# A change to a kernel

A Trainium2 kernel in Tile for eight cores. Each change is traced through the code before it is run; then its result is given, and at the end why.

## The reference

~~~python
import numpy as np
import jax
import jax.numpy as jnp
def _softmax(x, axis=-1):
    return jax.nn.softmax(x, axis=axis)
def _gelu(x):
    return jax.nn.gelu(x, approximate=True)
def _silu(x):
    return jax.nn.silu(x)
def _sigmoid(x):
    return jax.nn.sigmoid(x)
def _layernorm(x, axis=-1, eps=1e-5):
    m = jnp.mean(x, axis=axis, keepdims=True)
    v = jnp.var(x, axis=axis, keepdims=True)
    return (x - m) / jnp.sqrt(v + eps)
def _scatter_add(tgt, idx, src, axis=0):
    return tgt.at[idx].add(src)
def _segment_sum(src, seg, n):
    return jax.ops.segment_sum(src, seg, n)
kernel_name = 'mk_adj_preln_d1_adj_512_4799a3'
def setup_float32(seed: int = 0):
    np.random.seed(seed)
    _w = jnp.asarray
    def _rec_inputs():
        import jax
        import jax.numpy as jnp
        _gk = jax.random.key(0)
        x = -0.0002928 + 1 * jax.random.normal(jax.random.fold_in(_gk, 1), (8192, 512), jnp.float32)
        _a = jax.random.bernoulli(jax.random.fold_in(_gk, 2), 0.000488281, (8192, 8192))
        _a = jnp.logical_or(_a, jnp.swapaxes(_a, -1, -2))
        _a = jnp.logical_or(_a, jnp.eye(8192, dtype=bool))
        _af = _a.astype(jnp.float32)
        _af = _af * jax.random.uniform(jax.random.fold_in(_gk, 3), (8192, 8192), jnp.float32, 0.05, 5.41998)
        adj = _af
        return x, adj
    x, adj = _rec_inputs()
    def _L0_gnn_setup():
        import jax, jax.numpy as jnp
        import numpy as np
        N = 8192
        D = 512
        EPS = 1e-12
        key = jax.random.key(0)
        k1, k2 = jax.random.split(key)
        cur = jax.random.normal(k1, (N, D), dtype=jnp.float32)
        incidence_m = jax.random.normal(k2, (N, N), dtype=jnp.float32)
        return {'cur': cur, 'incidence_m': incidence_m}
    _L0_gnn_all = _L0_gnn_setup()
    _L0_gnn_in = {k: v for k, v in _L0_gnn_all.items() if k in ()}
    del _L0_gnn_all
    return {
        "x": x,
        "adj": adj,
    }
def reference_float32(x, adj):
    import jax
    import jax.numpy as jnp
    def _L0_gnn_ref(cur, incidence_m):
        import jax, jax.numpy as jnp
        import numpy as np
        N = 8192
        D = 512
        EPS = 1e-12
        mask = incidence_m > 0
        head = jax.lax.stop_gradient(mask.astype(incidence_m.dtype))
        head = head / jnp.maximum(jnp.sqrt(jnp.sum(head * head, axis=-1, keepdims=True)), EPS)
        inc = incidence_m + head
        edge_fea = inc @ cur
        edge_degree = jnp.sum(inc, axis=-1, keepdims=True)
        return edge_fea / edge_degree
    h = jnp.maximum(_layernorm(x, axis=-1), 0.0)
    x = x + _L0_gnn_ref(h, adj)
    return x
_drawn_inputs = setup_float32
def setup_float32(seed=0):
    import zlib
    import numpy as np
    out = dict(_drawn_inputs(seed))
    spreads = {}
    factors = {}
    for name, (base, spread) in spreads.items():
        noise = np.random.default_rng([zlib.crc32(name.encode()), seed]).standard_normal(out[name].shape)
        drawn = base * np.exp(spread * noise) if base else spread * noise
        out[name] = jnp.asarray(drawn.astype(out[name].dtype))
    for name, factor in factors.items():
        out[name] = (out[name] * factor).astype(out[name].dtype)
    return out
def setup_inputs():
    return {k: jnp.asarray(v).astype(jnp.bfloat16) for k, v in setup_float32(0).items()}
def reference(**inputs):
    out = reference_float32(**{k: v.astype(jnp.float32) for k, v in inputs.items()})
    return jax.tree.map(lambda v: v.astype(jnp.bfloat16), out)
~~~

## The kernel

This version passes the check below.

~~~python
import concourse.bass as bass
from concourse import mybir
AF = mybir.ActivationFunctionType
ALU = mybir.AluOpType
BF = mybir.dt.bfloat16
F16 = mybir.dt.float16
F32 = mybir.dt.float32
U32 = mybir.dt.uint32
ET = mybir.EngineType
GROUPS = [list(range(8))]
NB = 8
def input_shard_spec():
    return {
        "x": (("core_a", "core_b", "hbm"), None),
        "adj": (("core_a", "core_b", "hbm"), None),
    }
def kernel(tc, ins, outs):
    nc = tc.nc
    x, adj, out = ins["x"], ins["adj"], outs[0]
    adj_v = adj[:, :].rearrange("(i m c e) (r q f) -> m e q c i r f", i=4, m=4, c=32, e=2, r=8, q=4)
    out_v = out[:, :].rearrange("(r i m c e) d -> m e i c r d", r=8, i=4, m=4, c=32, e=2)
    x_v = x[:, :].rearrange("(i m c e) d -> m i c e d", i=4, m=4, c=32, e=2)
    with (
        tc.sbuf_pool(name="one", bufs=1) as one,
        tc.sbuf_pool(name="work", bufs=2) as wk,
        tc.psum_pool(name="ps", bufs=2) as pp,
    ):
        nc.scalar.preload_act_table_set("sqrt_and_others")
        xs = one.tile([128, 8, 512], BF, name="xs")
        A, S, SQ, RP, DEG, AT, PS = {}, {}, {}, {}, {}, {}, {}
        tiny = one.tile([128, 1], F32, name="tiny")
        nc.vector.memset(tiny[:], -1.1754944e-38)
        epsc = one.tile([128, 1], F32, name="epsc")
        nc.vector.memset(epsc[:], 1e-5)
        half = one.tile([128, 1], F32, name="half")
        nc.vector.memset(half[:], 4096.0)
        Bq = one.tile([128, 128], BF, name="Bq")
        nc.gpsimd.memset(Bq[:], 1.0)
        for q in range(4):
            v = Bq[32 * q:32 * q + 32, :].rearrange("p (b i) -> p b i", b=4)
            nc.gpsimd.affine_select(out=v, in_=v, compare_op=ALU.is_equal, fill=0.0, base=0,
                                    pattern=[[0, 4], [-1, 32]], channel_multiplier=1)
        sel = one.tile([128, 2, 4], F32, name="sel")
        nc.vector.memset(sel[:], 0.0)
        for q in range(4):
            nc.vector.memset(sel[32 * q:32 * q + 32, :, q:q + 1], 1.0)
        Ht = [one.tile([128, 8, 512], BF, name=f"H{t}") for t in range(8)]
        def load(b, eng):
            if b not in A:
                A[b] = wk.tile([128, 4, 8, 256], BF, name="a", bufs=3)
            for i in range(4):
                for q in range(4):
                    eng.dma_start(out=A[b][32 * q:32 * q + 32, i], in_=adj_v[b // 2, b % 2, q, :, i])
        def flat(b, i):
            return A[b][:, i].rearrange("p r f -> p (r f)")
        def junk():
            return pp.tile([128, 2048], F32, name="junk", bufs=1)
        def sign(b, i, cnt):
            nc.scalar.activation(junk()[:], flat(b, i), AF.Sign, bias=tiny[:], accum_out=cnt[:, i:i + 1])
        def dve_count(b, i, cnt):
            j = wk.tile([128, 2048], BF, name="hd", bufs=3)
            nc.vector.tensor_scalar(out=j[:], in0=flat(b, i), scalar1=0.0, scalar2=0.0, op0=ALU.is_gt, op1=ALU.add,
                                    accum_out=cnt[:, i:i + 1])
            nc.vector.tensor_scalar(out=cnt[:, i:i + 1], in0=cnt[:, i:i + 1], scalar1=2.0, scalar2=-2048.0,
                                    op0=ALU.mult, op1=ALU.add)
        def count_cast(cnt):
            ch = wk.tile([128, 4], F16, name="ch")
            nc.vector.tensor_copy(out=ch[:], in_=cnt[:])
            return ch
        def count_mm(b, ch):
            pc = pp.tile([128, 4], F32, name="pc", bufs=1)
            nc.tensor.matmul(pc[:], Bq[:], ch[:], start=True, stop=True)
            SQ[b] = wk.tile([128, 4], F32, name="sq", bufs=3)
            nc.scalar.activation(SQ[b][:], pc[:], AF.Sqrt, bias=half[:], scale=0.5)
        def recip_s(b):
            S[b] = wk.tile([128, 4], F32, name="s", bufs=3)
            nc.vector.tensor_scalar(out=S[b][:], in0=SQ[b][:], scalar1=1e-12, scalar2=None, op0=ALU.max)
            nc.vector.reciprocal(S[b][:], S[b][:])
        def asum(b, i):
            if i == 0:
                RP[b] = wk.tile([128, 4], F32, name="rp", bufs=3)
            nc.scalar.activation(junk()[:], flat(b, i), AF.Copy, accum_out=RP[b][:, i:i + 1])
        HD = {}
        def p_head(b, m):
            HD[b, m] = hd = wk.tile([128, 4, 8, 64], BF, name="hd", bufs=3)
            for i in range(4):
                nc.vector.tensor_scalar(out=hd[:, i], in0=A[b][:, i, :, 64 * m:64 * m + 64], scalar1=0.0,
                                        scalar2=S[b][:, i:i + 1], op0=ALU.is_gt, op1=ALU.mult)
        def p_add(b, m):
            hd = HD[b, m]
            nc.vector.tensor_tensor(out=hd[:], in0=A[b][:, :, :, 64 * m:64 * m + 64], in1=hd[:], op=ALU.add)
        def p_tr(b, m):
            AT[b, m] = wk.tile([128, 8, 128], U32, name="AT", bufs=9)
            nc.vector.transpose(out=AT[b, m][:].rearrange("p r (i c) -> p i r c", i=4),
                                in_=HD.pop((b, m))[:].bitcast(U32))
        def mm(b, m, e, d0=0, d1=512):
            if m == 0 and e == 0 and (b, d0) not in PS:
                PS[b, d0] = pp.tile([128, 512], F32, name="ps", bufs=2)
            for r in range(8):
                w = AT[b, m][:, r, :].bitcast(BF).rearrange("p (i e) -> p i e", e=2)
                nc.tensor.matmul(PS[b, d0][:, :d1 - d0], w[:, :, e], Ht[2 * m + e][:, r, d0:d1],
                                 start=(m + e + r == 0), stop=(m == 3 and e == 1 and r == 7))
        def deg_prep(b):
            hl2 = wk.tile([128, 2, 4], BF, name="hl2")
            nc.vector.tensor_copy(out=hl2[:, 0, :], in_=RP[b][:])
            nc.vector.tensor_tensor(out=hl2[:, 1, :], in0=RP[b][:], in1=hl2[:, 0, :], op=ALU.subtract)
            return hl2
        def deg_mm(b, hl2):
            pd = pp.tile([128, 2, 4], F32, name="pd", bufs=1)
            nc.tensor.matmul(pd[:].rearrange("p a b -> p (a b)"), Bq[:], hl2[:].rearrange("p a b -> p (a b)"),
                             start=True, stop=True)
            return pd
        def deg_fin(b, pd):
            dj = wk.tile([128, 2, 4], F32, name="dj")
            d1 = wk.tile([128, 1], F32, name="d1")
            deg = wk.tile([128, 1], F32, name="deg")
            nc.vector.tensor_tensor_reduce(out=dj[:, 0, :], in0=SQ[b][:], in1=sel[:, 0, :],
                                           scale=1.0, scalar=0.0, op0=ALU.mult, op1=ALU.add, accum_out=d1[:])
            nc.vector.tensor_tensor_reduce(out=dj[:], in0=pd[:], in1=sel[:],
                                           scale=1.0, scalar=d1[:], op0=ALU.mult, op1=ALU.add, accum_out=deg[:])
            nc.vector.reciprocal(deg[:], deg[:])
            DEG[b] = deg
        def fin(b, d0=0, d1=512):
            n = d1 - d0
            o = wk.tile([128, n], BF, name=f"o{n}")
            nc.vector.scalar_tensor_tensor(out=o[:], in0=PS[b, d0][:, :n], scalar=DEG[b][:], in1=xs[:, b, d0:d1],
                                           op0=ALU.mult, op1=ALU.add)
            recv = wk.tile([128, 8, n], BF, name="recv")
            with tc.collective(replica_groups=GROUPS, sems=1, shared_outs=[recv[:]]) as cc:
                inc = cc.remote_dma_broadcast_einops(recv[:], o[:], remote_sem=cc.sems[0],
                                                     repeat="R p f -> S p R f")
                cc.wait_inc(cc.sems[0], inc, acquire=[recv[:]])
            eng = nc.sync if b >= 6 else nc.gpsimd
            for i in range(4):
                eng.dma_start(out=out_v[b // 2, b % 2, i][:, :, d0:d1], in_=recv[32 * i:32 * i + 32])
        with tc.manual_schedule(engines={ET.PE, ET.DVE, ET.Activation, ET.SP}):
            for m in range(0, 4, 2):
                for i in range(4):
                    nc.sync.dma_start(
                        out=xs[32 * i:32 * i + 32, 2 * m:2 * m + 4, :].rearrange("c (m e) d -> c m (e d)", m=2),
                        in_=x_v[m:m + 2, i].rearrange("m c e d -> c m (e d)"))
            load(0, nc.sync)
            load(1, nc.sync)
            st = one.tile([128, 8, 6], F32, name="st")
            mv = one.tile([128, 8, 2], F32, name="mv")
            rstd = one.tile([128, 8], F32, name="rstd")
            A[2] = wk.tile([128, 4, 8, 256], BF, name="a", bufs=3)
            hl = A[2][:].rearrange("p i (e x r) f -> p (i e) x (r f)", e=2, x=2)[:, :, 0]
            ev = []
            def at(t, f, *args):
                ev.append((t, len(ev), f, args))
            def run():
                for _, _, f, args in sorted(ev, key=lambda v: v[:2]):
                    f(*args)
                ev.clear()
            CNT, HL2 = {}, {}
            def warm(n):
                PS[1, 0] = pp.tile([128, 512], F32, name="ps", bufs=2)
                for _ in range(n):
                    nc.tensor.matmul(PS[1, 0][:], Bq[:], xs[:, 0, :], start=True, stop=True)
            def do_sign(b, i, on_dve=False):
                if i == 0:
                    CNT[b] = wk.tile([128, 4], F32, name="cnt", bufs=3)
                (dve_count if on_dve else sign)(b, i, CNT[b])
            def do_count_cast(b):
                CNT[b] = count_cast(CNT[b])
            def do_count_mm(b):
                count_mm(b, CNT.pop(b))
                recip_s(b)
            def do_count(b):
                do_count_cast(b)
                do_count_mm(b)
            def do_deg_prep(b):
                HL2[b] = deg_prep(b)
            def do_deg(b):
                deg_fin(b, deg_mm(b, HL2.pop(b)))
            def piece(t, b, m):
                at(t, p_head, b, m)
                at(t + 2.2, p_add, b, m)
                at(t + 4.6, p_tr, b, m)
            def piece_now(t, b, m):
                at(t, p_head, b, m)
                at(t + 0.001, p_add, b, m)
                at(t + 0.002, p_tr, b, m)
            for t in range(8):
                nc.vector.bn_stats(out=st[:, t, :], in_=xs[:, t, :])
            for t in range(8):
                nc.vector.bn_aggr(out=mv[:, t, :], in_=st[:, t, :])
            do_sign(0, 0)
            nc.scalar.activation(rstd[:], mv[:, :, 1], AF.Sqrt, bias=epsc[:])
            do_sign(0, 1, True)
            nc.vector.reciprocal(rstd[:], rstd[:])
            for t in range(8):
                nc.vector.tensor_scalar(out=hl[:, t, :], in0=xs[:, t, :], scalar1=mv[:, t, 0:1],
                                        scalar2=rstd[:, t:t + 1], op0=ALU.subtract, op1=ALU.mult)
            with tc.collective(replica_groups=GROUPS, sems=8, shared_outs=[h[:] for h in Ht]) as cc:
                def send(t):
                    nc.vector.tensor_scalar(out=hl[:, t, :], in0=hl[:, t, :], scalar1=0.0, scalar2=None, op0=ALU.max)
                    inc = cc.remote_dma_broadcast_einops(Ht[t][:], hl[:, t, :], remote_sem=cc.sems[t],
                                                         repeat="R p f -> S p R f")
                    cc.wait_inc(cc.sems[t], inc, acquire=[Ht[t][:]])
                at(19, do_sign, 0, 2)
                at(20.5, do_sign, 0, 3, True)
                at(21.5, do_count, 0)
                for i in range(3):
                    at((21.4, 24, 26)[i], do_sign, 1, i)
                at(22.7, p_head, 0, 0)
                at(23.8, send, 0)
                at(24, send, 1)
                at(26.6, do_sign, 1, 3, True)
                at(27.8, do_count_cast, 1)
                at(27.9, p_add, 0, 0)
                at(29.0, p_tr, 0, 0)
                at(29.1, do_count_mm, 1)
                at(34.1, load, 2, nc.sync)
                at(22.5, warm, 15)
                piece_now(30.1, 1, 0)
                for t in range(2, 8):
                    at(27.95 if t < 4 else 34.0, send, t)
                at(30.4, mm, 0, 0, 0)
                at(32.5, mm, 0, 0, 1)
                run()
            for k, (m, b) in enumerate(((1, 0), (1, 1), (2, 0), (2, 1), (3, 0), (3, 1))):
                piece_now(35 + 3.6 * k, b, m)
            for m in range(4):
                for b in range(2):
                    for e in range(2):
                        if m + b > 0:
                            at(30.4 + 8.4 * m + 4.2 * b + 2.1 * e, mm, b, m, e)
            for i in range(4):
                at(32 + 2 * i, asum, 0, i)
                at(40 + 2 * i, asum, 1, i)
                at((48, 50, 52, 58)[i], do_sign, 2, i, i == 3)
                at(60 + 2 * i, do_sign, 3, i)
            at(50, load, 3, nc.sync)
            at(59.6, do_count, 2)
            at(68, do_count, 3)
            for b in range(2):
                at(48 + b, do_deg_prep, b)
                at(62.5 + 0.3 * b, do_deg, b)
            def T(b):
                return 64.2 + 16.8 * (b - 2)
            for b in range(2, NB):
                for m in range(4):
                    if b == 2 and m < 2:
                        piece_now(60 + 3.6 * m, b, m)
                    else:
                        piece(T(b) - 12 + 4.2 * m if b > 2 else 60 + 3.6 * m, b, m)
                    if b < NB - 1:
                        for e in range(2):
                            at(T(b) + 4.2 * m + 2.1 * e, mm, b, m, e)
                    else:
                        for e in range(2):
                            for d in range(2):
                                at(T(b) + 8.4 * d + 2.1 * m + 1.05 * e, mm, b, m, e, 256 * d, 256 * d + 256)
                for i in range(4):
                    at((T(b) + 0.8 if b < NB - 1 else T(b) - 8) + 2 * i, asum, b, i)
                    if b >= 4:
                        at(T(b) - 26 + 2 * i, do_sign, b, i)
                if b >= 4:
                    at(T(b) - 14.5, do_count, b)
                    at(T(b) - 45, load, b, nc.sync)
                at(T(b) + (10 if b < NB - 1 else 1), do_deg_prep, b)
                at(T(b) + (14.6 if b < NB - 1 else 3), do_deg, b)
            for b in range(NB - 1):
                at(T(b + 1) + 0.3 if b > 0 else 63.6, fin, b)
            at(T(NB - 1) + 8.5, fin, NB - 1, 0, 256)
            at(T(NB - 1) + 17, fin, NB - 1, 256, 512)
            run()
~~~

## The check

Each version is built for the chip and then run in the instruction-level simulator with its race detector on. The run must end, and the outputs must be finite and agree with the reference within bounds. A version can fail by a data race, a semaphore race, a deadlock, NaN or inf, wrong values, a read of memory that it has not written, or a refusal by the build. The simulator fills memory that was never written with NaN and refuses most reads of bytes that still belong to an earlier tile. Tile gives a tile its slot at its first write; tiles of one tag take their slots in the order in which the code first writes them, while other ready work may be reordered; a deadlock over slots is found when the kernel is built.

## Change 1, to the kernel above

~~~diff
--- before.py
+++ after.py
@@ -63,43 +63,46 @@
                                     accum_out=cnt[:, i:i + 1])
             nc.vector.tensor_scalar(out=cnt[:, i:i + 1], in0=cnt[:, i:i + 1], scalar1=2.0, scalar2=-2048.0,
                                     op0=ALU.mult, op1=ALU.add)
-        def count_cast(cnt):
+        def count_cast(cnt, i0=0, i1=4):
             ch = wk.tile([128, 4], F16, name="ch")
-            nc.vector.tensor_copy(out=ch[:], in_=cnt[:])
+            nc.vector.tensor_copy(out=ch[:, i0:i1], in_=cnt[:, i0:i1])
             return ch
-        def count_mm(b, ch):
+        def count_mm(b, ch, i0=0, i1=4):
             pc = pp.tile([128, 4], F32, name="pc", bufs=1)
-            nc.tensor.matmul(pc[:], Bq[:], ch[:], start=True, stop=True)
-            SQ[b] = wk.tile([128, 4], F32, name="sq", bufs=3)
-            nc.scalar.activation(SQ[b][:], pc[:], AF.Sqrt, bias=half[:], scale=0.5)
-        def recip_s(b):
-            S[b] = wk.tile([128, 4], F32, name="s", bufs=3)
-            nc.vector.tensor_scalar(out=S[b][:], in0=SQ[b][:], scalar1=1e-12, scalar2=None, op0=ALU.max)
-            nc.vector.reciprocal(S[b][:], S[b][:])
+            nc.tensor.matmul(pc[:, i0:i1], Bq[:], ch[:, i0:i1], start=True, stop=True)
+            if i0 == 0:
+                SQ[b] = wk.tile([128, 4], F32, name="sq", bufs=3)
+            nc.scalar.activation(SQ[b][:, i0:i1], pc[:, i0:i1], AF.Sqrt, bias=half[:], scale=0.5)
+        def recip_s(b, i0=0, i1=4):
+            if i0 == 0:
+                S[b] = wk.tile([128, 4], F32, name="s", bufs=3)
+            nc.vector.tensor_scalar(out=S[b][:, i0:i1], in0=SQ[b][:, i0:i1], scalar1=1e-12, scalar2=None, op0=ALU.max)
+            nc.vector.reciprocal(S[b][:, i0:i1], S[b][:, i0:i1])
         def asum(b, i):
             if i == 0:
                 RP[b] = wk.tile([128, 4], F32, name="rp", bufs=3)
             nc.scalar.activation(junk()[:], flat(b, i), AF.Copy, accum_out=RP[b][:, i:i + 1])
         HD = {}
-        def p_head(b, m):
-            HD[b, m] = hd = wk.tile([128, 4, 8, 64], BF, name="hd", bufs=3)
-            for i in range(4):
-                nc.vector.tensor_scalar(out=hd[:, i], in0=A[b][:, i, :, 64 * m:64 * m + 64], scalar1=0.0,
+        def p_head(b, m, i0=0, i1=4):
+            if (b, m) not in HD:
+                HD[b, m] = wk.tile([128, 4, 8, 64], BF, name="hd", bufs=3)
+            for i in range(i0, i1):
+                nc.vector.tensor_scalar(out=HD[b, m][:, i], in0=A[b][:, i, :, 64 * m:64 * m + 64], scalar1=0.0,
                                         scalar2=S[b][:, i:i + 1], op0=ALU.is_gt, op1=ALU.mult)
-        def p_add(b, m):
-            hd = HD[b, m]
-            nc.vector.tensor_tensor(out=hd[:], in0=A[b][:, :, :, 64 * m:64 * m + 64], in1=hd[:], op=ALU.add)
-        def p_tr(b, m):
-            AT[b, m] = wk.tile([128, 8, 128], U32, name="AT", bufs=9)
-            nc.vector.transpose(out=AT[b, m][:].rearrange("p r (i c) -> p i r c", i=4),
-                                in_=HD.pop((b, m))[:].bitcast(U32))
-        def mm(b, m, e, d0=0, d1=512):
-            if m == 0 and e == 0 and (b, d0) not in PS:
+        def p_add(b, m, i0=0, i1=4):
+            hd = HD[b, m][:, i0:i1]
+            nc.vector.tensor_tensor(out=hd, in0=A[b][:, i0:i1, :, 64 * m:64 * m + 64], in1=hd, op=ALU.add)
+        def p_tr(b, m, i0=0, i1=4):
+            if (b, m) not in AT:
+                AT[b, m] = wk.tile([128, 8, 128], U32, name="AT", bufs=9)
+            nc.vector.transpose(out=AT[b, m][:].rearrange("p r (i c) -> p i r c", i=4)[:, i0:i1],
+                                in_=HD[b, m][:, i0:i1].bitcast(U32))
+        def mm(b, m, e, r, d0=0, d1=512):
+            if m + e + r == 0 and (b, d0) not in PS:
                 PS[b, d0] = pp.tile([128, 512], F32, name="ps", bufs=2)
-            for r in range(8):
-                w = AT[b, m][:, r, :].bitcast(BF).rearrange("p (i e) -> p i e", e=2)
-                nc.tensor.matmul(PS[b, d0][:, :d1 - d0], w[:, :, e], Ht[2 * m + e][:, r, d0:d1],
-                                 start=(m + e + r == 0), stop=(m == 3 and e == 1 and r == 7))
+            w = AT[b, m][:, r, :].bitcast(BF).rearrange("p (i e) -> p i e", e=2)
+            nc.tensor.matmul(PS[b, d0][:, :d1 - d0], w[:, :, e], Ht[2 * m + e][:, r, d0:d1],
+                             start=(m + e + r == 0), stop=(m == 3 and e == 1 and r == 7))
         def deg_prep(b):
             hl2 = wk.tile([128, 2, 4], BF, name="hl2")
             nc.vector.tensor_copy(out=hl2[:, 0, :], in_=RP[b][:])
@@ -162,14 +165,11 @@
                 if i == 0:
                     CNT[b] = wk.tile([128, 4], F32, name="cnt", bufs=3)
                 (dve_count if on_dve else sign)(b, i, CNT[b])
-            def do_count_cast(b):
-                CNT[b] = count_cast(CNT[b])
-            def do_count_mm(b):
-                count_mm(b, CNT.pop(b))
-                recip_s(b)
-            def do_count(b):
-                do_count_cast(b)
-                do_count_mm(b)
+            CH = {}
+            def do_cast(b, i0=0, i1=4):
+                CH[b, i0] = count_cast(CNT[b], i0, i1)
+            def do_cmm(b, i0=0, i1=4):
+                count_mm(b, CH.pop((b, i0)), i0, i1)
             def do_deg_prep(b):
                 HL2[b] = deg_prep(b)
             def do_deg(b):
@@ -201,69 +201,87 @@
                     cc.wait_inc(cc.sems[t], inc, acquire=[Ht[t][:]])
                 at(19, do_sign, 0, 2)
                 at(20.5, do_sign, 0, 3, True)
-                at(21.5, do_count, 0)
+                at(21.5, do_cast, 0)
+                at(21.6, do_cmm, 0)
+                at(22.2, recip_s, 0)
                 for i in range(3):
                     at((21.4, 24, 26)[i], do_sign, 1, i)
                 at(22.7, p_head, 0, 0)
                 at(23.8, send, 0)
                 at(24, send, 1)
+                at(25, p_add, 0, 0)
                 at(26.6, do_sign, 1, 3, True)
-                at(27.8, do_count_cast, 1)
-                at(27.9, p_add, 0, 0)
-                at(29.0, p_tr, 0, 0)
-                at(29.1, do_count_mm, 1)
-                at(34.1, load, 2, nc.sync)
-                at(22.5, warm, 15)
-                piece_now(30.1, 1, 0)
-                for t in range(2, 8):
-                    at(27.95 if t < 4 else 34.0, send, t)
-                at(30.4, mm, 0, 0, 0)
-                at(32.5, mm, 0, 0, 1)
+                at(27.8, do_cast, 1)
+                at(27.9, do_cmm, 1)
+                at(28, p_tr, 0, 0)
+                at(22.5, warm, 14)
+                at(29, recip_s, 1)
+                at(29.1, p_head, 1, 0)
+                at(29.2, send, 2)
+                at(29.3, send, 3)
+                at(29.4, p_add, 1, 0)
+                at(29.5, p_tr, 1, 0)
+                for t in range(4, 8):
+                    at(29.6, send, t)
                 run()
+            at(32, load, 2, nc.sync)
             for k, (m, b) in enumerate(((1, 0), (1, 1), (2, 0), (2, 1), (3, 0), (3, 1))):
-                piece_now(35 + 3.6 * k, b, m)
+                piece_now(34.5 + 3.6 * k, b, m)
+            def mms(t, b, m, e):
+                for r in range(8):
+                    at(t + 0.263 * r, mm, b, m, e, r)
             for m in range(4):
                 for b in range(2):
                     for e in range(2):
-                        if m + b > 0:
-                            at(30.4 + 8.4 * m + 4.2 * b + 2.1 * e, mm, b, m, e)
+                        mms(30.4 + 8.4 * m + 4.2 * b + 2.1 * e, b, m, e)
             for i in range(4):
                 at(32 + 2 * i, asum, 0, i)
                 at(40 + 2 * i, asum, 1, i)
                 at((48, 50, 52, 58)[i], do_sign, 2, i, i == 3)
-                at(60 + 2 * i, do_sign, 3, i)
+                at(59.5 + 2 * i, do_sign, 3, i)
             at(50, load, 3, nc.sync)
-            at(59.6, do_count, 2)
-            at(68, do_count, 3)
+            for i0, i1, t in ((0, 3, 56.5), (3, 4, 59.2)):
+                at(t, do_cast, 2, i0, i1)
+                at(t + 0.1, do_cmm, 2, i0, i1)
+                at(t + 0.9, recip_s, 2, i0, i1)
+            for m in range(3):
+                for f in (p_head, p_add, p_tr):
+                    at(57.5 if m == 0 else 60.2 + m, f, 2, m, 0, 3)
+                    at(60.3 + m, f, 2, m, 3, 4)
             for b in range(2):
                 at(48 + b, do_deg_prep, b)
-                at(62.5 + 0.3 * b, do_deg, b)
+                at(54.1 + 0.3 * b, do_deg, b)
             def T(b):
-                return 64.2 + 16.8 * (b - 2)
+                return 64.0 + 16.8 * (b - 2)
             for b in range(2, NB):
                 for m in range(4):
-                    if b == 2 and m < 2:
-                        piece_now(60 + 3.6 * m, b, m)
-                    else:
-                        piece(T(b) - 12 + 4.2 * m if b > 2 else 60 + 3.6 * m, b, m)
-                    if b < NB - 1:
-                        for e in range(2):
-                            at(T(b) + 4.2 * m + 2.1 * e, mm, b, m, e)
-                    else:
-                        for e in range(2):
+                    if b > 2:
+                        piece(T(b) - 12 + 4.2 * m, b, m)
+                    elif m == 3:
+                        piece_now(T(b) + 5, b, m)
+                    for e in range(2):
+                        if b < NB - 1:
+                            mms(T(b) + 4.2 * m + 2.1 * e, b, m, e)
+                        else:
                             for d in range(2):
-                                at(T(b) + 8.4 * d + 2.1 * m + 1.05 * e, mm, b, m, e, 256 * d, 256 * d + 256)
+                                for r in range(8):
+                                    at(T(b) + 8.4 * d + 2.1 * m + 1.05 * e + 0.13 * r, mm, b, m, e, r,
+                                       256 * d, 256 * d + 256)
                 for i in range(4):
                     at((T(b) + 0.8 if b < NB - 1 else T(b) - 8) + 2 * i, asum, b, i)
                     if b >= 4:
                         at(T(b) - 26 + 2 * i, do_sign, b, i)
+                if b >= 3:
+                    z = 2 if b == 3 else 0
+                    at(T(b) - 15.6 + z, do_cast, b)
+                    at(T(b) - 15.5 + z, do_cmm, b)
+                    at(T(b) - 12.2, recip_s, b)
                 if b >= 4:
-                    at(T(b) - 14.5, do_count, b)
                     at(T(b) - 45, load, b, nc.sync)
                 at(T(b) + (10 if b < NB - 1 else 1), do_deg_prep, b)
                 at(T(b) + (14.6 if b < NB - 1 else 3), do_deg, b)
             for b in range(NB - 1):
-                at(T(b + 1) + 0.3 if b > 0 else 63.6, fin, b)
+                at(T(b + 1) + 0.3 if b > 0 else 60.25, fin, b)
             at(T(NB - 1) + 8.5, fin, NB - 1, 0, 256)
             at(T(NB - 1) + 17, fin, NB - 1, 256, 512)
             run()
~~~

### Trace

1. Hunks, in order.
   - `count_cast`, `count_mm` and `recip_s` gain column ranges `i0:i1` (tags `ch`, `pc`, `sq`, `s`). `recip_s` is no longer called from the count.
   - `p_head`, `p_add` and `p_tr` gain `i0:i1` (tags `hd`, `AT`). `HD.pop` becomes `HD[b, m]`.
   - `mm` issues one matmul for a given `r`.
   - `do_count*` become `do_cast` and `do_cmm` with a dict `CH`.
   - First event list: the block 1 count and piece move, warm drops to 14, sends 2..7 are re-timed, and `mm` 0,0 and `load` 2 leave the collective.
   - Second list: block 2 is split into columns 0:3 and 3:4. `T` starts at 64.0, `do_deg` 0/1 at 54.1/54.4, `fin` 0 at 60.25.

2. Partial counts: does any read meet an unwritten column? Block 2 signs run at 48, 50, 52 (columns 0..2) and at 58 on DVE (column 3). `do_cast` 2 over 0:3 is at 56.5 and over 3:4 at 59.2. Each call makes its own `ch`, writes `ch[:, i0:i1]`, and the matmul reads `ch[:, i0:i1]`. `pc[:, i0:i1]` is likewise written and read over one range. Nothing reads the unwritten rest.

3. `SQ[2]` and `S[2]` are created only for `i0 == 0`. The first `do_cmm` at 56.6 makes `SQ[2]`, and the second at 59.3 fills column 3. `recip_s` at 57.4 makes `S[2]`, and at 60.1 fills column 3. `deg_fin` for block 2 reads all four `SQ` columns at 64.0+14.6 = 78.6. The key `(b, i0)` in `CH` is stored and popped with the same pair: (2,0), (2,3), and (b,0) elsewhere.

4. Operand legality of the narrow forms: the moving operand `ch[:, 3:4]` starts 6 bytes into an fp16 row, a multiple of 2. `pc[:, 3:4]` starts at byte 12 and is fp32, so the 4-byte PSUM write rule holds. A one-column matmul fits the 512-column bound. `start=True` clears bits over the bank, but `pc` holds no other open group, and its tile has the bank to itself.

5. Split pieces of block 2. For m=0, head, add and transpose on 0:3 sit at 57.5 and on 3:4 at 60.3. Equal times sort by insertion, and the `f` loop inserts head, add, transpose in that order. For m=1 the times are 61.2 and 61.3; for m=2, 62.2 and 62.3. `recip_s` at 57.4 precedes the first head, and that at 60.1 precedes the first column-3 head. m=3 is `piece_now` at 69.0. Every first `mm` of a piece (64.0, 68.2, 72.4, 76.6) follows the piece's transposes.

6. Does the sliced transpose place the same bytes? The output view `p r (i c) -> p i r c` is sliced on `i`, giving [128, n, 8, 32] in uint32. The input slice [128, n, 8, 64] bf16 becomes [128, n, 8, 32]. Each 32x32 block has fixed `i` and `r`, so 0:3 and 3:4 together cover what one instruction covered.

7. `hd`, three slots shared with `dve_count`. Up to the end of the first list: two counts, then piece (0,0) at 22.7, a count at 26.6, and piece (1,0) at 29.1, after `p_tr` 0,0 at 28. In block 2, (2,0) is open from 57.5 to 60.3 while the count at 58 takes another. (2,1) opens at 61.2, when the count tile has no reader left. Later `piece` calls overlap by two: (3,0) lasts to 73.4 and (3,1) opens at 73.0; (2,3) lives only around 69.0. At most three are open, and no DVE instruction waits on a later DVE instruction. Dropping `pop` leaves the dictionary entry; keys are never reused by another piece.

8. `AT`, nine slots. First writes: (0,0), (1,0), six more at 34.5 to 52.5, then (2,0) at 57.5 as the ninth. The tenth, (2,1) at 61.2, needs the matmuls of (0,0), emitted from 30.4. (2,2) needs (1,0), from 34.6. Releases come from PE work that was emitted earlier, so no cycle forms.

9. `ps`, two banks. `warm` writes `PS[1, 0]` first, then `mm` 0,0 makes `PS[0, 0]`. Block 0 ends at 57.7+1.841 = 59.541, before `fin` 0 at 60.25. Block 1 ends at 63.741; block 2 begins at 64.0. Should `PS[2, 0]` take block 1's slot, it waits for `fin` 1 at 64.3; no DVE instruction before that needs a block 2 matmul, and `DEG[1]` was made at 54.4. `PS[7, 0]` at 148.0 follows `fin` 5 at 131.5; `PS[7, 256]` at 156.4 follows `fin` 6 at 148.3.

10. Accumulation order with single-`r` events: the spacing gives 7 x 0.263 = 1.841 under 2.1, and in the last block 7 x 0.13 = 0.91 under 1.05. So groups stay whole, r=0 carries `start` first, and r=7 of m=3, e=1 carries `stop` last. The interleaved groups of blocks 0 and 1 are in separate banks. Since each bank's first matmul clears only its own bank (the Trainium skill, PSUM page), neither disturbs the other.

11. Small tags. `sq`: block 3 at 67.3 needs `do_deg` 0 at 54.1. Block 5 at 98.9 needs deg 2 at 78.6. `s`: block 3 at 68.6 needs p_head (0,3) at 48.9. `cnt`: block 3 at 59.5 reuses block 0's, cast at 21.5. `deg` (two slots): block 2 at 78.6 needs `fin` 0 at 60.25. `do_deg` 0/1 read `HL2` from 48/49, and those read `RP`, complete at 38 and 46. Blocks 3 and up: signs end by 65.5 for block 3 and T-20 later; cast is at 67.2 or T-15.6, recip at T-12.2, first head at T-12. Each precedes its reader.

12. `A`, three slots. `load` 3 at 50 follows (0,3) at 48.9; `load` 4 at 52.6 follows (1,3) at 52.502. `load` 5 at 69.4 precedes `asum` 2,3 at 70.8 in the list, so SP waits for ACT. ACT needs nothing from block 5 before 88.4, so that wait ends. `load` 6 at 86.2 waits for `asum` 3,3 at 87.6 in the same harmless way.

13. Collective: can `load` 2 overwrite `hl` while a broadcast still reads it? It writes the same tile `A[2]`, after all eight sends and now after the `with` closes, and Tile tracks the write after the reads. The sends still number eight with one semaphore each. Relu of sends 2..7 waits on `p_head` 1,0, which waits on `do_cmm` 1 at 27.9, behind `warm` on PE. None of these needs a send with a later number. The first `mm` reads `Ht[0]` after the acquire inside the `with`. How the builder closes the collective is not printed.

14. Weighing: no fault was found. The riskiest new access is `p_head` on column 3 of `S[2]` at 60.3, closed by `at(t + 0.9, recip_s, 2, i0, i1)` at 60.1. The remaining doubt is the builder's treatment of the one-slice transpose and of the matmuls moved out of the collective. The forecast is a pass.

Verdict before the run: it passes the check (chance of passing: 87 in 100).

### Result

The version passed the check.

## Why change 1 passed

A near version read memory that it had not written, or went out of bounds:

~~~text
concourse.bass_interp.WorkerFailure: Worker process crashed during simulation: 2 (exit code 1), 3 (exit code 1), 4 (exit code 1), 5 (exit code 1), 6 (exit code 1), 7 (exit code 1), 8 (exit code 1)
Worker 2 raised RuntimeError: Attempt to read data for sbuf tensor cnt_585 (id: 73) accessed memory that's potentially conflicting with
- cnt_195 (line 166, id: 26)
(The other workers' errors are in this exception's `raised`, and on stderr.)
~~~

From that version to this one:

~~~diff
--- before.py
+++ after.py
@@ -239,5 +239,5 @@
                 at(40 + 2 * i, asum, 1, i)
                 at((48, 50, 52, 58)[i], do_sign, 2, i, i == 3)
-                at(60 + 2 * i, do_sign, 3, i)
+                at(59.5 + 2 * i, do_sign, 3, i)
             at(50, load, 3, nc.sync)
             for i0, i1, t in ((0, 3, 56.5), (3, 4, 59.2)):
@@ -273,6 +273,7 @@
                         at(T(b) - 26 + 2 * i, do_sign, b, i)
                 if b >= 3:
-                    at(T(b) - 15.6, do_cast, b)
-                    at(T(b) - 15.5, do_cmm, b)
+                    z = 2 if b == 3 else 0
+                    at(T(b) - 15.6 + z, do_cast, b)
+                    at(T(b) - 15.5 + z, do_cmm, b)
                     at(T(b) - 12.2, recip_s, b)
                 if b >= 4:
~~~

It holds because every `cnt` column is written before the cast reads it. Block 3 was the easiest to break: its signs come from a different rule than those of later blocks.

With `T(3)` = 64.0 + 16.8 = 80.8, `at(59.5 + 2 * i, do_sign, 3, i)` puts its signs at 59.5, 61.5, 63.5 and 65.5. `at(T(b) - 15.6 + z, do_cast, b)`, with `z` = 2, puts the cast at 67.2. The matmul follows at 67.3, the reciprocal at 68.6 and the first `p_head` at 68.8.

In the near version the signs were at 60, 62, 64 and 66, but the cast was at 65.2. `count_cast` therefore read `cnt[:, 0:4]` before column 3 was written. `cnt` has `bufs=3`, so block 3's tile takes block 0's slot, and those bytes still belonged to the old tile. The message's `cnt_585` against `cnt_195` is likely that pair. The refusal rule is in the check and the message.

Hunk 2 alone would suffice, since 67.2 is after 66; hunk 1 alone would not, since its last sign at 65.5 still comes after the cast at 65.2 (neither was run alone). The kernel before the change cast at 68, after the same sign at 66. Blocks from 4 on sign last at T - 20, before T - 15.6.

On a chip. No chip run of this version is shown, and a pass in the simulator leaves that open.

The trace in hindsight. Step 11 decides the case: block 3's signs "end by 65.5" and its cast is "at 67.2", the order that the near version broke. Step 14 ranked column 3 of `S[2]` as the riskiest access instead; that access is sound (60.1 before 60.3), but the near run points to `cnt` of block 3. Step 13 rested on the closing of the collective, which is not printed, and step 14 kept doubts about the sliced transpose and the matmuls moved out of the `with`; the pass settles all three for the simulator only.

To carry over. When a hand-timed schedule moves a reader to a formula in the block number, compute it for the first block it covers, and check that every column it reads is written earlier, above all in a tile that reuses a slot.
